# A change to a kernel

A Trainium2 kernel in raw Bass. Each change is traced through the code before it is run; then its result is given, and at the end why.

## The kernel

This version passes the check below. Parts that the changes do not touch are left out, as marked.

~~~python
from contextlib import ExitStack
import concourse.bass as bass
import numpy as np
from concourse import mybir
ALU = mybir.AluOpType
ACT = mybir.ActivationFunctionType
F32 = mybir.dt.float32
BF16 = mybir.dt.bfloat16
AX_X = mybir.AxisListType.X
RMAX = bass.bass_isa.ReduceOp.max
P = 128
B, N, D = 8, 1024, 128
NT = N // P
# ... lines 14 to 18 left out
G, GN, DH = 5, 25, 256
GROUPS = [list(range(25)), [0, 1, 2, 3, 4, 5, 6, 7, 8], [0, 9, 10, 11, 12, 13, 14],
# ... lines 21 to 23 left out
EPS = 1e-5
# ... lines 25 to 44 stand in the diff
    return ({key: 5 + n % 3 for n, key in enumerate(keys)},
            {key: keys[n - 3] if n >= 3 else None for n, key in enumerate(keys)})
BANK, BEFORE = bank_plan()
def build(nc, a):
    with ExitStack() as ctx:
# ... lines 50 to 73 left out
        maskall = sb("maskall", [P, B * NT])
# ... lines 75 to 78 left out
        xr = sb("xr", [P, NT, D])
        yr = sb("yr", [P, NT, D])
# ... lines 81 to 84 left out
        v0_all = sb("v0", [P, NT * H0 * (D0 + 1) + C0 - D0 - 1])
        v0 = v0_all[:, 0:NT * H0 * (D0 + 1)].rearrange("p (t h c) -> p t h c", t=NT, h=H0)
# ... lines 87 to 89 left out
        tB = sb("tB", [P, NT, H0])
        tE = sb("tE", [P, NT, H0])
        tmx = sb("tmx", [P, H0])
        tall = sb("tall", [P, H0])
# ... lines 94 to 108 left out
        h25 = oT[:, 0, 0:G * 2 * GN].rearrange("p (g n) -> p g n", g=G * 2)
        f25 = sb("f25", [GN, D])
        flata = ringa[:].rearrange("p a n -> p (a n)")
        sup1 = flata[0:GN, 0:G * DH]
        sup2 = flata[0:GN, 2 * N:2 * N + G * D]
        o25 = flata[0:GN, 3 * N:3 * N + G * D].rearrange("p (g d) -> p g d", g=G)
        adjb = sb("adjb", [P, 2, HALF])
        neg = sb("neg", [P, 2, N], BF16)
        negT = sb("negT", [P, NT, N], BF16)
        x3 = sb("x3", [P, NT, D])
        qk_all = sb("qk", [P, 2, H3 * N], BF16)
        qk = qk_all[0:KQ + 1].rearrange("p s (h n) -> p s h n", h=H3)
        qs, ks = qk[:, 0], qk[:, 1]
        ring = sb("ring", [P, SLOTS, N])
        flat = ring[:].rearrange("p a n -> p (a n)")
        parts = flat[:, 0:3 * N].bitcast(BF16).rearrange("p (s c n) -> p s c n", s=2, c=3)
        rest = ring[:, 3:5]
# ... lines 126 to 132 left out
        x3T, o3n = oz[:, 0], oz[:, 1].rearrange("p (t d) -> p t d", t=NT)
# ... lines 134 to 139 left out
        mrow = ring[0:B * NT, 6, 0:P]
# ... lines 141 to 161 left out
        mask_ok = signal("mask_ok")
# ... lines 163 to 167 left out
        nadjT_ok = signal("nadjT_ok")
# ... lines 169 to 201 left out
        s1_ok = signal("s1_ok")
# ... lines 203 to 205 left out
        negT_ok = signal("negT_ok", head=1)
# ... lines 207 to 218 left out
        neg_ok = signal("neg_ok", 2 * NT, head=2)
# ... lines 220 to 235 left out
        shift_in = signal("shift_in", 16)
# ... lines 237 to 239 left out
        oT3_ok = signal("oT3_ok", 2)
# ... lines 241 to 253 left out
        def at(eng, b, s, k):
            if isinstance(b, int):
                return PER[s] * b + k + HEAD[s]
            value = registers[eng]
            eng.reg_mul(value, b[0], PER[s])
            eng.reg_add(value, value, PER[s] * b[1] + k + HEAD[s])
            return value
# ... lines 261 to 276 left out
        def turns(eng, early, late):
# ... lines 278 to 287 stand in the diff
        def _(sp):
            def load(dst, src, **how):
                sp.dma_start(dst, src, **how).then_inc(weights_in, 16)
            for n, name in enumerate(names):
                load(raw[:, n, :], a[name])
            load(ident[:], a["ident"])
            load(gpair[:], a["gpair"])
            load(grow[:], a["grow"])
            sp.wait_ge(setup_g, 1)
            for h in range(H0):
                for half in range(2):
                    load(ablk[D0 * h:D0 * h + D0, H0 * half + h:H0 * half + h + 1],
                         a["L0_gnn_a"][h, D0 * half:D0 * half + D0].rearrange("(d o) -> d o", o=1))
            for n, name in enumerate(["L1_gnn_a1", "L1_gnn_a2", "L1_gnn_b"]):
                load(acol[:, n:n + 1], a[name].rearrange("(d o) -> d o", o=1))
            load(b1x[:, 0:D], a["L1_gnn_b"].rearrange("(o d) -> o d", o=1))
            load(attb, a["L1_gnn_att_b"].rearrange("(o d) -> o d", o=1))
            load(w2a[:].rearrange("p (g e) -> p g e", g=G), a["L2_gnn_W1"].rearrange("g d e -> d g e"))
            load(b2a[:], a["L2_gnn_b1"].rearrange("g (c e) -> e (g c)", e=P), allow_slow_non_contiguous=True)
            load(w2b[:].rearrange("p (g c) d -> p g c d", g=G), a["L2_gnn_W2"].rearrange("g (c e) d -> e g c d", e=P))
            load(b2b[:], a["L2_gnn_b2"].rearrange("(o g) d -> o (g d)", o=1))
            load(fus, a["L2_gnn_fusion_w"].rearrange("(o g) -> o g", o=1).broadcast_to([GN, G]))
            load(web[:], a["L3_gnn_W_e"].rearrange("h o -> o h").broadcast_to([P, H3]))
            load(mrow, a["nodemask"].rearrange("b (t p) -> (b t) p", p=P))
# ... lines 312 to 338 stand in the diff
                    sp.wait_ge(part3_ok, at(sp, b, part3_ok, side + 1))
                    sp.dma_start(parts_d[side].rearrange("c p n -> p c n"), parts[:, side]).then_inc(parts_out, 16)
                sp.wait_ge(parts_out, at(sp, b, parts_out, 32))
                for g in range(2):
                    heads = slice(4 * g, 4 * g + 4)
                    for side in range(2):
                        for t, pair in enumerate(TERMS):
# ... lines 346 to 368 stand in the diff
        @block.gpsimd
        def _(pool):
# ... lines 371 to 376 left out
            pool.wait_ge(setup_g, 6)
# ... lines 378 to 383 stand in the diff
                pool.wait_ge(agr_ok, at(pool, b, agr_ok, 1))
                pool.tensor_tensor(agr[:], a25[:].unsqueeze(1).broadcast_to([GN, G, GN]), gpair[:], ALU.mult)\
# ... lines 386 to 406 stand in the diff
                        pool.wait_ge(y0_ok, at(pool, b, y0_ok, 1))
                    pool.tensor_tensor(
                        eh.rearrange("p t (h d) -> p t h d", h=2),
# ... lines 410 to 418 stand in the diff
                        pool.wait_ge(adjb_in[half], at(pool, b, adjb_in[half], 16 * (t + 1)))
# ... lines 420 to 441 stand in the diff
            act.wait_ge(setup_v, 5)
# ... lines 443 to 446 left out
            def early(b):
                def root(layer):
                    act.wait_ge(ln_aggr, at(act, b, ln_aggr, NT * (layer + 1)))
# ... lines 450 to 560 stand in the diff
            steps = [0]
# ... lines 562 to 575 left out
            step(nc.vector.tensor_copy(maskall[:], banks(2, 1)[:, 0:B * NT]))
# ... lines 577 to 591 left out
                                                op0=ALU.mult, op1=ALU.mult))
# ... lines 593 to 633 stand in the diff
                                dve.wait_ge(c_ok, at(dve, b, c_ok, h + 1))
                            if m >= 2 and q == 0:
                                dve.wait_ge(pv0, at(dve, b, pv0, m - 1))
# ... lines 637 to 643 stand in the diff
                    dve.wait_ge(o0_ps, at(dve, b, o0_ps, g + 1))
# ... lines 645 to 647 left out
                    nc.vector.scalar_tensor_tensor(out=den[:, :, mine], in0=emp[:, :, mine], scalar=float(N),
# ... lines 649 to 654 stand in the diff
                    dve.wait_ge(den0_ok, at(dve, b, den0_ok, 2 * g + 2))
# ... lines 656 to 668 stand in the diff
                        "p (t n) -> p t n", t=k)[:, :, D]).then_inc(s2_ok, 1)
                dve.wait_ge(agr_ok, at(dve, b, agr_ok, 2))
                nc.vector.reduce_sum(deg[:, 0], agr[:], AX_X).then_inc(deg_ok, 1)
                dve.wait_ge(deg_ok, at(dve, b, deg_ok, 1))
# ... lines 673 to 679 stand in the diff
                dve.wait_ge(dinv_ok, at(dve, b, dinv_ok, 2))
# ... lines 681 to 684 left out
# ... lines 685 to 698 stand in the diff
# ... lines 699 to 709 left out
                for o, t in sums:
# ... lines 711 to 730 stand in the diff
                                            ALU.max, ALU.mult).then_inc(o25_ok, 1)
                dve.wait_ge(o25_ok, at(dve, b, o25_ok, G))
# ... lines 733 to 745 stand in the diff
                    dve.wait_ge(mx_ok, at(dve, b, mx_ok, max(k - 1, 0)))
                    dve.wait_ge(mxs_ps, at(dve, b, mxs_ps, k + 1)).then_inc(waits_alone, 1)
                    nc.vector.tensor_tensor_reduce(
# ... lines 749 to 768 stand in the diff
                dve.wait_ge(sh_ok, at(dve, b, sh_ok, 1))
# ... lines 770 to 778 stand in the diff
# ... lines 779 to 781 left out
# ... lines 782 to 804 stand in the diff
# ... lines 805 to 808 left out
            tr(banks(2, 1)[:, 0:B * NT], mrow, ident[0:B * NT, 0:B * NT]).then_inc(setup_t, 1)
# ... lines 810 to 819 left out
# ... lines 820 to 825 stand in the diff
                        if u >= 3:
                            pe.wait_ge(adjT_ok, at(pe, b, adjT_ok, u - 2))
                        for j in range(4):
# ... lines 829 to 852 stand in the diff
                        elif g == 1:
                            pe.wait_ge(y0_ok, at(pe, b, y0_ok, 1))
                        for half in range(2):
# ... lines 856 to 865 stand in the diff
                            for q in range(2):
                                first = (H0 * t + 2 * g + q) * (D0 + 1)
                                last = mm(banks(half, 1)[C0 * q:C0 * (q + 1)], v0_all[:, first:first + C0],
# ... lines 869 to 881 stand in the diff
                for _, bank, t, k in threes():
                    for i in range(k):
                        out = bank[:, i * (D + 1):(i + 1) * (D + 1)]
# ... lines 885 to 891 stand in the diff
# ... lines 892 to 894 left out
# ... lines 895 to 941 stand in the diff
                        reader = {"max": mx_ok, "score": p3_ok, "shift": shT_ok}[what]
# ... lines 943 to 948 left out
                def scores(k):
                    g, t, q, half = unit(k)
                    out, cols = free(("score", k)), slice(half * HALF, (half + 1) * HALF)
                    mm(out, identb[:], negT[:, t, cols], start=True, stop=False)
                    mm(out, ks[:, 4 * g + q, t * P:(t + 1) * P], qs[:, 4 * g + q, cols], start=False, stop=True)\
# ... lines 954 to 959 stand in the diff
# ... lines 960 to 963 left out
# ... lines 964 to 1024 stand in the diff
        'L3_gnn_W_k', 'L3_gnn_W_v', 'L3_gnn_W_e', 'L3_gnn_W_o']
def shape_constants():
    pair = np.zeros((GN, G, GN), np.float32)
    row = np.zeros((GN, G), np.float32)
    for g, nodes in enumerate(GROUPS):
        row[nodes, g] = 1.0
        pair[np.ix_(nodes, [g], nodes)] = 1.0
    return {"ident": np.eye(P, dtype=np.float32), "gpair": pair, "grow": row}
def kernel(**inputs):
# ... lines 1034 to 1044 left out
    aps["out"] = nc.dram_tensor("out_nodes", (B, N, D), F32, kind="ExternalOutput").ap()
    build(nc, aps)
    return _run(nc, [arrays], core_ids=[0]).results[0]["out_nodes"]
~~~

## The check

Each version is built for the chip and then run in the instruction-level simulator with its race detector on. The run must end, and the outputs must be finite and agree with the reference within bounds. A version can fail by a data race, a semaphore race, a deadlock, NaN or inf, wrong values, a read of memory that it has not written, or a refusal by the build. The simulator fills memory that was never written with NaN and refuses most reads of bytes that still belong to an earlier tile.

## Change 1, to the kernel above

~~~diff
--- before.py
+++ after.py
@@ -25,20 +25,23 @@
 TERMS = [(0, 0), (0, 1), (1, 0), (1, 1), (0, 2), (2, 0)]
 KQ = D3 * len(TERMS)
 SLOTS = 7
-A_STAGES = ([("adj", t) for t in range(NT)] + ["h0", "tB"]
-            + [s for g in range(2) for s in [("c", g)] + [("p0", g, t) for t in range(NT)] + [("o", g)]]
-            + ["ln0", "h1", "s1", "att1", "ln1", "sup1", "h25", "sup2", "o25", "ln2"])
-B_STAGES = (["x3", "qk", "parts", "stack"] + [("max", t) for t in range(NT)]
-            + ["shift"] + [s for g in range(2) for s in [("att", g, t) for t in range(NT)] + [("end", g)]]
-            + ["on", "z", "ln3"])
+A_STAGES = (["load"] + [("adj", t) for t in range(NT)] + ["h0", "h0x", "tall", "tB", "v0"]
+            + [s for g in range(2) for s in [("c", g, 0), ("c", g, 1)] + [("p0", g, t) for t in range(NT)]
+               + [("o", g), ("y0", g)]]
+            + ["mean0", "ln0", "h1", "s1"] + [("att1", t) for t in range(NT)] + ["y1", "mean1", "ln1", "x25", "sup1", "h25",
+               "sup2", "o25", "f25", "mean2", "ln2", "negT"])
+B_STAGES = (["x3", "x3T", "qk", "rest", "parts", "stack"] + [("max", t, c) for t in range(NT) for c in range(4)]
+            + ["shift", "shift row"]
+            + [s for g in range(2) for s in [("att", g, t, c) for t in range(NT) for c in range(2)] + [("end", g)]]
+            + ["o3", "on", "z", "mean3", "ln3"])
 def merged():
     order, a = [], 0
     for n in range(len(B_STAGES)):
-        order.append("B")
-        while a < (len(A_STAGES) - 1) * (n + 1) // len(B_STAGES):
-            order.append("A")
+        order.append(("B", B_STAGES[n]))
+        while a < (len(A_STAGES) - 2) * (n + 1) // len(B_STAGES):
+            order.append(("A", A_STAGES[a]))
             a += 1
-    return order + ["A"]
+    return order + [("A", s) for s in A_STAGES[a:]]
 ORDER = merged()
 def bank_plan():
     keys = [("max", k) for k in range(16 * NT)] + [("shift", 0)] + [("score", k) for k in range(16 * NT)]
@@ -278,10 +281,12 @@
             for _ in early(0):
                 pass
             with eng.Fori(0, B - 1) as r:
-                stages = {"A": early((r, 1)), "B": late((r, 0))}
-                left = {"A": list(A_STAGES), "B": list(B_STAGES)}
-                for which in ORDER:
-                    assert next(stages[which]) == left[which].pop(0)
+                work = {"A": early((r, 1)), "B": late((r, 0))}
+                coming = {which: next(work[which]) for which in work}
+                for which, stage in ORDER:
+                    if coming[which] == stage:
+                        coming[which] = next(work[which], None)
+                assert coming == {"A": None, "B": None}
             for _ in late(B - 1):
                 pass
         @block.sync
@@ -312,27 +317,27 @@
             for s in (adjT_ps, agr_ok, ln_ok, negT_ok, neg_ok, mx_ok, sc_ps, y3_ok, stored, *stack_in):
                 sp.wait_ge(setup_v, SETUP_V).then_inc(s, HEAD[s])
             def early(b):
+                yield "load"
                 sp.wait_ge(ln_ok, at(sp, b, ln_ok, 0))
                 sp.dma_start(xr[:], of(x_d, b)).then_inc(x_in, 16)
                 for t in range(NT):
+                    yield "adj", t
                     sp.wait_ge(adjT_ps, at(sp, b, adjT_ps, 2 * t - 2))
                     sp.wait_ge(agr_ok, at(sp, b, agr_ok, 1 if t >= 2 else 0))
                     sp.dma_start(adja[:, t % 2], of(a["adj"], b)[t * P:(t + 1) * P]).then_inc(adja_in[t % 2], 16)
-                    yield "adj", t
-                for s in A_STAGES[NT:]:
-                    yield s
             def late(b):
+                yield "x3"
                 def load_adj(t):
                     for half in range(2):
                         sp.wait_ge(neg_ok, at(sp, b, neg_ok, 2 * t + half - 1))
                         sp.dma_start(adjb[:, half], of(a["adj"], b)[t * P:(t + 1) * P, half * HALF:(half + 1) * HALF])\
                             .then_inc(adjb_in[half], 16)
                 load_adj(0)
-                yield "x3"
+                yield "qk"
                 load_adj(1)
-                yield "qk"
+                yield "parts"
                 load_adj(2)
-                yield "parts"
+                yield "stack"
                 for g in range(2):
                     sp.wait_ge(stack_in[g], at(sp, b, stack_in[g], 0))
                 for side in range(2):
@@ -346,23 +351,16 @@
                             sp.dma_start(qk[D3 * t:D3 * t + D3, side, heads, :],
                                          parts_d[side, pair[side]].rearrange("(h d) n -> d h n", h=H3)[:, heads])\
                                 .then_inc(stack_in[g], 16)
-                yield "stack"
-                for t in range(NT):
+                for t in range(NT):
+                    yield "max", t, 0
                     if t + 3 < NT:
                         load_adj(t + 3)
-                    yield "max", t
+                yield "shift row"
                 sp.wait_ge(shT_ok, at(sp, b, shT_ok, 1))
                 sp.dma_start(qs[KQ:KQ + 1].rearrange("o h (t n) -> o (h t) n", n=P), shT[:]).then_inc(shift_in, 16)
-                yield "shift"
-                for g in range(2):
-                    for t in range(NT):
-                        yield "att", g, t
-                    yield "end", g
-                yield "on"
-                yield "z"
+                yield "ln3"
                 sp.wait_ge(ln3_ok, at(sp, b, ln3_ok, NT))
                 sp.dma_start(of(out_d, b), o3n).then_inc(stored, 16)
-                yield "ln3"
             turns(sp, early, late)
             sp.wait_ge(stored, at(sp, B, stored, 0))
         W_ALL = 16 * (len(names) + 3 + 2 * H0 + 3 + 1 + 1 + 4 + 2 + 1)
@@ -378,6 +376,7 @@
             pool.memset(v3[:, :, :, D3:D3 + 1], 1.0).then_inc(setup_g, 1)
             pool.wait_ge(setup_v, SETUP_V)
             def early(b):
+                yield "adj", 0
                 pool.wait_ge(adja_in[0], at(pool, b, adja_in[0], 16))
                 pool.wait_ge(ln_ok, at(pool, b, ln_ok, 0))
                 pool.tensor_tensor(a25[:], adja[0:GN, 0, 0:GN], ident[0:GN, 0:GN], ALU.add).then_inc(agr_ok, 1)
@@ -386,21 +385,17 @@
                     .then_inc(agr_ok, 1)
                 first = b * NT if isinstance(b, int) else (b[0] + b[1]) * NT
                 pool.tensor_copy(msk[:], maskall[:, bass.ds(first, NT)]).then_inc(mask_ok, 1)
-                for t in range(NT):
-                    yield "adj", t
-                yield "h0"
+                yield "tall"
                 pool.wait_ge(tmax_ok, at(pool, b, tmax_ok, 1)).then_inc(waits_alone, 1)
                 pool.partition_all_reduce(tall[:], tmx[:], P, RMAX).then_inc(tall_ok, 1)
+                yield "v0"
                 pool.wait_ge(tBE_ok, at(pool, b, tBE_ok, 2))
                 pool.wait_ge(h0_ok, at(pool, b, h0_ok, 3))
                 pool.tensor_tensor(v0[:, :, :, 0:D0], hx[:, :, 0:D].rearrange("p t (h d) -> p t h d", h=H0),
                                    tB[:].unsqueeze(3).broadcast_to([P, NT, H0, D0]), ALU.mult).then_inc(v0_ok, 1)
                 pool.tensor_copy(v0[:, :, :, D0:D0 + 1], tB[:].unsqueeze(3)).then_inc(v0_ok, 1)
-                yield "tB"
                 for g in range(2):
-                    yield "c", g
-                    for t in range(NT):
-                        yield "p0", g, t
+                    yield "y0", g
                     pool.wait_ge(emp_ok, at(pool, b, emp_ok, g + 1))
                     pool.wait_ge(hsum_ok, at(pool, b, hsum_ok, 1))
                     if g == 1:
@@ -410,9 +405,6 @@
                         emp[:, :, 2 * g:2 * g + 2].unsqueeze(3).broadcast_to([P, NT, 2, D0]),
                         hsum[:, C0 * g:C0 * g + C0].rearrange("p (h d) -> p h d", h=2).unsqueeze(1)
                         .broadcast_to([P, NT, 2, D0]), ALU.mult).then_inc(eh_ok, 1)
-                    yield "o", g
-                for s in A_STAGES[A_STAGES.index("ln0"):]:
-                    yield s
             def late(b):
                 def mask(t):
                     for half in range(2):
@@ -420,22 +412,19 @@
                         pool.wait_ge(mx_ok, at(pool, b, mx_ok, 2 * H3 * max(t - 1, 0))).then_inc(waits_alone, 1)
                         pool.tensor_scalar(neg[:, t % 2, half * HALF:(half + 1) * HALF], adjb[:, half], -1.0, BIG,
                                            ALU.add, ALU.mult).then_inc(neg_ok, 1)
+                yield "x3"
                 mask(0)
-                yield "x3"
+                yield "qk"
                 mask(1)
-                yield "qk"
+                yield "parts"
                 for side in range(2):
                     pool.wait_ge(part2_ok, at(pool, b, part2_ok, side + 1))
                     pool.tensor_tensor(parts[:, side, 2], rest[:, side], parts[:, side, 1], ALU.subtract)\
                         .then_inc(part3_ok, 1)
-                yield "parts"
-                yield "stack"
-                for t in range(NT):
+                for t in range(NT):
+                    yield "max", t, 3
                     if t + 2 < NT:
                         mask(t + 2)
-                    yield "max", t
-                for s in B_STAGES[B_STAGES.index("shift"):]:
-                    yield s
             turns(pool, early, late)
         @block.scalar
         def _(act):
@@ -450,111 +439,108 @@
                     nc.scalar.activation(sd[:], mv[:, :, 1], ACT.Sqrt, bias=epst[:, 0:1]).then_inc(ln_root, 1)
                 act.wait_ge(negT_ok, at(act, b, negT_ok, 0))
                 for t in range(NT):
+                    yield "adj", t
                     for part in range(2):
                         u = 2 * t + part
                         act.wait_ge(adjT_ps, at(act, b, adjT_ps, u + 1))
                         copy(adjT[:, 4 * part:4 * part + 4, t * P:(t + 1) * P],
                              banks(u % 3, 1).rearrange("p (j n) -> p j n", j=4), adjT_ok)
-                    yield "adj", t
+                yield "h0"
                 act.wait_ge(xT_ps, at(act, b, xT_ps, 1))
                 copy(xT[:], banks(0, 2), xT_ok)
+                yield "h0x"
                 act.wait_ge(t_ok, at(act, b, t_ok, 3))
                 for _, bank, t, k in threes():
                     copy(hx[:, t:t + k, 0:D],
                          bank[:, 0:k * (D + H0)].rearrange("p (t n) -> p t n", t=k)[:, :, 0:D], h0_ok)
-                yield "h0"
+                yield "v0"
                 act.wait_ge(hsum_ps, at(act, b, hsum_ps, 1))
                 copy(hsum[:], banks(2, 1)[:, 0:D], hsum_ok)
                 act.wait_ge(td_ok, at(act, b, td_ok, 1))
                 nc.scalar.activation(tB[:], tt[:], ACT.Exp, scale=0.2).then_inc(tBE_ok, 1)
                 nc.scalar.activation(tE[:], tt[:], ACT.Exp, scale=0.8).then_inc(tBE_ok, 1)
-                yield "tB"
                 for g in range(2):
                     for q in range(2):
+                        yield "c", g, q
                         act.wait_ge(c_relu, at(act, b, c_relu, 2 * g + q + 1))
                         nc.scalar.activation(cs[:, q], cs[:, q], ACT.Exp, scale=-0.8).then_inc(c_ok, 1)
-                    yield "c", g
-                    for t in range(NT):
-                        yield "p0", g, t
+                    yield "o", g
                     act.wait_ge(pv0, at(act, b, pv0, NT * (g + 1)))
                     copy(oT[:, g], banks(0, 2), oT0_ok)
-                    yield "o", g
+                yield "mean0"
                 root(0)
-                yield "ln0"
+                yield "h1"
                 act.wait_ge(xT_ps, at(act, b, xT_ps, 2))
                 copy(xT[:], banks(0, 2), xT_ok)
                 act.wait_ge(s2_ok, at(act, b, s2_ok, 3))
                 for _, bank, t, k in threes():
                     copy(hx[:, t:t + k, 0:D],
                          bank[:, 0:k * (D + 1)].rearrange("p (t n) -> p t n", t=k)[:, :, 0:D], h1_ok)
-                yield "h1"
+                yield "s1"
                 act.wait_ge(s1_ps, at(act, b, s1_ps, 1))
                 copy(cs[:, 0], banks(0, 2), s1_ok)
                 act.wait_ge(deg_ok, at(act, b, deg_ok, 3))
                 nc.scalar.activation(deg[:, 3], deg[:, 2], ACT.Sqrt).then_inc(degroot_ok, 1)
-                yield "s1"
-                act.wait_ge(s1_ok, at(act, b, s1_ok, 1))
-                for t in range(NT):
+                for t in range(NT):
+                    yield "att1", t
+                    if t == 0:
+                        act.wait_ge(s1_ok, at(act, b, s1_ok, 1))
                     if t >= 2:
                         act.wait_ge(p1_ok, at(act, b, p1_ok, t - 1))
                     nc.scalar.activation(oT[:, t % 2], cs[:, 0], ACT.Sigmoid, bias=s2[:, t:t + 1]).then_inc(sig_ok, 1)
-                yield "att1"
+                yield "mean1"
                 root(1)
-                yield "ln1"
+                yield "x25"
                 act.wait_ge(x25_ps, at(act, b, x25_ps, 1))
                 copy(x25T[:], banks(0, 1)[:, 0:GN], x25_ok)
+                yield "sup1"
                 act.wait_ge(sup1_ps, at(act, b, sup1_ps, 1))
                 copy(sup1, banks(0, 3)[0:GN, 0:G * DH], sup1_ok)
-                yield "sup1"
-                yield "h25"
+                yield "sup2"
                 act.wait_ge(sup2_ps, at(act, b, sup2_ps, 1))
                 copy(sup2, banks(1, 2)[0:GN, 0:G * D], sup2_ok)
-                yield "sup2"
-                yield "o25"
+                yield "mean2"
                 root(2)
-                yield "ln2"
             def late(b):
+                yield "x3T"
                 act.wait_ge(x3T_ps, at(act, b, x3T_ps, 1))
                 copy(x3T, banks(3, 2), x3T_ok)
-                yield "x3"
+                yield "qk"
                 for side, scale in enumerate([0.25, 1.0]):
                     act.wait_ge(qk_ps, at(act, b, qk_ps, side + 1))
                     copy(parts[:, side, 0], banks(5 - 2 * side, 2), part1_ok, scale)
+                yield "rest"
                 for side in range(2):
                     act.wait_ge(rest_ok, at(act, b, rest_ok, side + 1))
                     copy(parts[:, side, 1], rest[:, side], part2_ok)
-                yield "qk"
+                yield "parts"
                 act.wait_ge(v_ps, at(act, b, v_ps, 1))
                 copy(v3[:, :, :, 0:D3], banks(5, 2).rearrange("p (t h d) -> p t h d", t=NT, h=H3), v3_ok)
-                yield "parts"
-                yield "stack"
-                for t in range(NT):
-                    yield "max", t
+                yield "shift"
                 act.wait_ge(shT_ps, at(act, b, shT_ps, 1))
                 copy(shT[:], banks(BANK["shift", 0], 1)[0:H3 * NT, 0:P], shT_ok)
-                yield "shift"
                 for g in range(2):
                     for t in range(NT):
                         for k in range(8 * (NT * g + t), 8 * (NT * g + t + 1)):
+                            if k % 4 == 0:
+                                yield "att", g, t, k % 8 // 4
                             n, half = k // 2, k % 2
                             act.wait_ge(sc_ps, at(act, b, sc_ps, k + 1))
                             if n >= SLOTS and half == 0:
                                 act.wait_ge(pv3, at(act, b, pv3, (n - SLOTS) // 4 + 1))
                             nc.scalar.activation(ring[:, n % SLOTS, half * HALF:(half + 1) * HALF],
                                                  banks(BANK["score", k], 1), ACT.Exp).then_inc(p3_ok, 1)
-                        yield "att", g, t
+                    yield "end", g
                     act.wait_ge(pv3, at(act, b, pv3, NT * (g + 1)))
                     if g == 1:
                         act.wait_ge(stored, at(act, b, stored, 0))
                     copy(oz[:, g], banks(3, 2), oT3_ok)
-                    yield "end", g
+                yield "on"
                 act.wait_ge(onT_ps, at(act, b, onT_ps, 1))
                 copy(oz[:, 0], banks(3, 2), onT_ok)
-                yield "on"
-                yield "z"
+                yield "mean3"
                 act.wait_ge(ln3_aggr, at(act, b, ln3_aggr, NT))
                 nc.scalar.activation(sd3[:], mv3[:, :, 1], ACT.Sqrt, bias=epst[:, 0:1]).then_inc(ln3_root, 1)
-                yield "ln3"
             turns(act, early, late)
         @block.vector
         def _(dve):
@@ -593,41 +579,41 @@
             step(nc.vector.memset(qk[KQ:KQ + 1, :], 1.0))
             assert steps[0] == SETUP_V
             def early(b):
-                def norm(layer, src, out):
+                def means(layer, src):
                     for t in range(NT):
                         nc.vector.bn_stats(stats[:, t], src[:, t]).then_inc(ln_stats, 1)
                     dve.wait_ge(ln_stats, at(dve, b, ln_stats, NT * (layer + 1))).then_inc(waits_alone, 1)
                     for t in range(NT):
                         nc.vector.bn_aggr(mv[:, t], stats[:, t]).then_inc(ln_aggr, 1)
+                def norm(layer, src, out):
                     dve.wait_ge(ln_root, at(dve, b, ln_root, layer + 1))
                     nc.vector.reciprocal(sd[:], sd[:]).then_inc(ln_rec, 1)
                     dve.wait_ge(ln_rec, at(dve, b, ln_rec, layer + 1))
                     for t in range(NT):
                         nc.vector.tensor_scalar(out[:, t], src[:, t], mv[:, t, 0:1], sd[:, t:t + 1],
                                                 ALU.subtract, ALU.mult).then_inc(ln_ok, 1)
-                for t in range(NT):
-                    yield "adj", t
+                yield "h0"
                 dve.wait_ge(h0_ps, at(dve, b, h0_ps, 1))
                 for _, bank, t, k in threes():
                     nc.vector.tensor_copy(tt[:, t:t + k], bank[:, 0:k * (D + H0)].rearrange(
                         "p (t n) -> p t n", t=k)[:, :, D:D + H0]).then_inc(t_ok, 1)
                 dve.wait_ge(t_ok, at(dve, b, t_ok, 3))
                 nc.vector.reduce_max(tmx[:], tt[:].rearrange("p t h -> p h t"), AX_X).then_inc(tmax_ok, 1)
-                yield "h0"
+                yield "tall"
                 dve.wait_ge(tall_ok, at(dve, b, tall_ok, 1))
                 nc.vector.tensor_tensor(tt[:], tt[:], tall[:].unsqueeze(1).broadcast_to([P, NT, H0]), ALU.subtract)\
                     .then_inc(td_ok, 1)
-                yield "tB"
                 for g in range(2):
                     for q in range(2):
+                        yield "c", g, q
                         h = 2 * g + q
                         dve.wait_ge(s0_ps, at(dve, b, s0_ps, h + 1))
                         nc.vector.tensor_scalar(cs[:, q], banks(0, 2), tall[:, h:h + 1], 0.0, ALU.add, ALU.max)\
                             .then_inc(c_relu, 1)
-                    yield "c", g
                     if g == 0:
                         dve.wait_ge(tBE_ok, at(dve, b, tBE_ok, 2))
                     for t in range(NT):
+                        yield "p0", g, t
                         for q in range(2):
                             m, h = NT * g + t, 2 * g + q
                             if t == 0:
@@ -637,7 +623,7 @@
                             nc.vector.scalar_tensor_tensor(
                                 out=ringa[:, 2 * (m % 2) + q], in0=cs[:, q], scalar=tE[:, t, h:h + 1], in1=adjT[:, t],
                                 op0=ALU.max, op1=ALU.mult).then_inc(p0_ok, 1)
-                        yield "p0", g, t
+                    yield "o", g
                     O0 = tiles(0).rearrange("p t (h c) -> p t h c", c=C0)
                     mine = slice(2 * g, 2 * g + 2)
                     y4 = yr[:, :, C0 * g:C0 * g + C0].rearrange("p t (h d) -> p t h d", h=2)
@@ -649,6 +635,7 @@
                                                    in1=O0[:, :, :, D0], op0=ALU.mult, op1=ALU.add).then_inc(den0_ok, 1)
                     dve.wait_ge(den0_ok, at(dve, b, den0_ok, 2 * g + 1))
                     nc.vector.reciprocal(den[:, :, mine], den[:, :, mine]).then_inc(den0_ok, 1)
+                    yield "y0", g
                     dve.wait_ge(eh_ok, at(dve, b, eh_ok, g + 1))
                     nc.vector.tensor_tensor(y4, O0[:, :, :, 0:D0], eh.rearrange("p t (h d) -> p t h d", h=2),
                                             ALU.add).then_inc(y0_ok, 1)
@@ -656,13 +643,15 @@
                     dve.wait_ge(y0_ok, at(dve, b, y0_ok, 2 * g + 1))
                     nc.vector.tensor_tensor(y4, y4, den[:, :, mine].unsqueeze(3).broadcast_to([P, NT, 2, D0]), ALU.mult)\
                         .then_inc(y0_ok, 1)
-                    yield "o", g
+                yield "mean0"
                 dve.wait_ge(x_in, at(dve, b, x_in, 16))
                 dve.wait_ge(y0_ok, at(dve, b, y0_ok, 4))
                 nc.vector.tensor_tensor(yr[:], yr[:], xr[:], ALU.add).then_inc(y0_ok, 1)
                 dve.wait_ge(y0_ok, at(dve, b, y0_ok, 5))
+                means(0, yr)
+                yield "ln0"
                 norm(0, yr, xr)
-                yield "ln0"
+                yield "h1"
                 dve.wait_ge(h1_ps, at(dve, b, h1_ps, 1))
                 for _, bank, t, k in threes():
                     nc.vector.tensor_copy(s2[:, t:t + k], bank[:, 0:k * (D + 1)].rearrange(
@@ -673,7 +662,7 @@
                 nc.vector.tensor_scalar(deg[:, 1], deg[:, 0], 0.0, None, ALU.is_equal).then_inc(deg_ok, 1)
                 dve.wait_ge(deg_ok, at(dve, b, deg_ok, 2))
                 nc.vector.tensor_tensor(deg[:, 2], deg[:, 0], deg[:, 1], ALU.add).then_inc(deg_ok, 1)
-                yield "h1"
+                yield "s1"
                 dve.wait_ge(degroot_ok, at(dve, b, degroot_ok, 1))
                 nc.vector.reciprocal(deg[:, 2], deg[:, 3]).then_inc(dinv_ok, 1)
                 nc.vector.tensor_scalar(deg[:, 0], deg[:, 1], -1.0, 1.0, ALU.mult, ALU.add).then_inc(dinv_ok, 1)
@@ -685,14 +674,16 @@
                 dve.wait_ge(nadjT_ps, at(dve, b, nadjT_ps, 1))
                 nc.vector.tensor_tensor(nT[:], banks(2, 1)[0:GN, 0:G * GN].rearrange("p (g n) -> p g n", g=G), dinv,
                                         ALU.mult).then_inc(nadjT_ok, 1)
-                yield "s1"
-                dve.wait_ge(mask_ok, at(dve, b, mask_ok, 1))
-                for t in range(NT):
+                for t in range(NT):
+                    yield "att1", t
+                    if t == 0:
+                        dve.wait_ge(mask_ok, at(dve, b, mask_ok, 1))
                     dve.wait_ge(sig_ok, at(dve, b, sig_ok, t + 1))
                     if t >= 4:
                         dve.wait_ge(pv1, at(dve, b, pv1, t - 3))
                     nc.vector.scalar_tensor_tensor(out=ringa[:, t % 4], in0=oT[:, t % 2], scalar=msk[:, t:t + 1],
                                                    in1=adjT[:, t], op0=ALU.mult, op1=ALU.mult).then_inc(p1_ok, 1)
+                yield "y1"
                 dve.wait_ge(pv1, at(dve, b, pv1, NT))
                 sums = [(bank[:, 0:k * (D + 1)].rearrange("p (t n) -> p t n", t=k), slice(t, t + k))
                         for _, bank, t, k in threes()]
@@ -711,20 +702,20 @@
                     nc.vector.tensor_tensor(yr[:, t], o[:, :, 0:D],
                                             fac[:, t].unsqueeze(2).broadcast_to([P, t.stop - t.start, D]), ALU.mult)\
                         .then_inc(y1_ok, 1)
-                yield "att1"
+                yield "mean1"
                 dve.wait_ge(y1_ok, at(dve, b, y1_ok, 3))
                 nc.vector.tensor_tensor(yr[:], yr[:], xr[:], ALU.add).then_inc(y1_ok, 1)
                 dve.wait_ge(y1_ok, at(dve, b, y1_ok, 4))
+                means(1, yr)
+                yield "ln1"
                 norm(1, yr, xr)
-                yield "ln1"
-                yield "sup1"
+                yield "h25"
                 dve.wait_ge(h25_ps, at(dve, b, h25_ps, 1))
                 nc.vector.tensor_tensor(h25, banks(0, 1)[:, 0:2 * G * GN].rearrange("p (g n) -> p g n", n=GN),
                                         b2a[:].unsqueeze(2).broadcast_to([P, 2 * G, GN]), ALU.add).then_inc(h25_ok, 1)
                 dve.wait_ge(h25_ok, at(dve, b, h25_ok, 1))
                 nc.vector.tensor_scalar(h25, h25, 0.0, None, ALU.max).then_inc(h25_ok, 1)
-                yield "h25"
-                yield "sup2"
+                yield "o25"
                 dve.wait_ge(o25_ps, at(dve, b, o25_ps, 1))
                 for g in range(G):
                     nc.vector.tensor_scalar(o25[:, g], banks(0, 2)[0:GN, g * D:(g + 1) * D], 0.0, gw[:, g:g + 1],
@@ -733,13 +724,15 @@
                 nc.vector.tensor_reduce(f25[:], o25[:].rearrange("p g d -> p d g"), AX_X, ALU.add).then_inc(o25_ok, 1)
                 dve.wait_ge(o25_ok, at(dve, b, o25_ok, G + 1))
                 nc.vector.tensor_tensor(xr[0:GN, 0], xr[0:GN, 0], f25[:], ALU.add).then_inc(o25_ok, 1)
-                yield "o25"
+                yield "mean2"
                 dve.wait_ge(o25_ok, at(dve, b, o25_ok, G + 2))
+                means(2, xr)
+                yield "ln2"
                 dve.wait_ge(y3_ok, at(dve, b, y3_ok, 0))
                 norm(2, xr, x3)
+                yield "negT"
                 dve.wait_ge(sc_ps, at(dve, b, sc_ps, 0))
                 nc.vector.tensor_scalar(negT[:], adjT[:], -1.0, BIG, ALU.add, ALU.mult).then_inc(negT_ok, 1)
-                yield "ln2"
             def late(b):
                 def maximum(k):
                     t, h, half = max_unit(k)
@@ -749,20 +742,20 @@
                         out=junk[:, k % 2], in0=banks(BANK["max", k], 1), in1=neg[:, t % 2, half * HALF:(half + 1) * HALF],
                         scale=1.0, scalar=-3e38, op0=ALU.add, op1=ALU.max,
                         accum_out=mx[:, half, h, t:t + 1]).then_inc(mx_ok, 1)
-                yield "x3"
+                yield "qk"
                 for side, scale in enumerate([0.25, 1.0]):
                     dve.wait_ge(part1_ok, at(dve, b, part1_ok, side + 1))
                     nc.vector.scalar_tensor_tensor(out=rest[:, side], in0=banks(5 - 2 * side, 2), scalar=scale,
                                                    in1=parts[:, side, 0], op0=ALU.mult, op1=ALU.subtract)\
                         .then_inc(rest_ok, 1)
-                yield "qk"
-                yield "parts"
-                yield "stack"
-                for t in range(NT):
-                    dve.wait_ge(neg_ok, at(dve, b, neg_ok, 2 * t + 2))
+                for t in range(NT):
                     for k in range(2 * H3 * t, 2 * H3 * (t + 1)):
+                        if k % 4 == 0:
+                            yield "max", t, k % 16 // 4
+                        if k % 16 == 0:
+                            dve.wait_ge(neg_ok, at(dve, b, neg_ok, 2 * t + 2))
                         maximum(k)
-                    yield "max", t
+                yield "shift"
                 wb = web[:].unsqueeze(2).broadcast_to([P, H3, NT])
                 dve.wait_ge(mx_ok, at(dve, b, mx_ok, 2 * H3 * NT))
                 nc.vector.tensor_tensor(sh[:], mx[:, 0], mx[:, 1], ALU.max).then_inc(sh_ok, 1)
@@ -770,9 +763,7 @@
                 nc.vector.tensor_tensor(sh[:], sh[:], wb, ALU.add).then_inc(sh_ok, 1)
                 dve.wait_ge(sh_ok, at(dve, b, sh_ok, 2))
                 nc.vector.tensor_tensor(sh[:], wb, sh[:], ALU.subtract).then_inc(sh_ok, 1)
-                yield "shift"
-                for s in B_STAGES[B_STAGES.index("shift") + 1:B_STAGES.index("on")]:
-                    yield s
+                yield "o3"
                 for g in range(2):
                     O3 = tiles(3 + 2 * g).rearrange("p t (h c) -> p t h c", c=C3)
                     heads = slice(4 * g, 4 * g + 4)
@@ -782,23 +773,23 @@
                     nc.vector.tensor_tensor(
                         o3n[:, :, C0 * g:C0 * g + C0].rearrange("p t (h d) -> p t h d", h=4), O3[:, :, :, 0:D3],
                         den3[:, :, heads].unsqueeze(3).broadcast_to([P, NT, 4, D3]), ALU.mult).then_inc(on_ok, 1)
-                yield "on"
+                yield "z"
                 dve.wait_ge(z_ps, at(dve, b, z_ps, 1))
                 nc.vector.tensor_tensor(o3n, tiles(5), x3[:], ALU.add).then_inc(y3_ok, 1)
-                yield "z"
+                yield "mean3"
                 dve.wait_ge(y3_ok, at(dve, b, y3_ok, 1))
                 for t in range(NT):
                     nc.vector.bn_stats(stat3[:, t], o3n[:, t]).then_inc(ln3_stats, 1)
                 dve.wait_ge(ln3_stats, at(dve, b, ln3_stats, NT)).then_inc(waits_alone, 1)
                 for t in range(NT):
                     nc.vector.bn_aggr(mv3[:, t], stat3[:, t]).then_inc(ln3_aggr, 1)
+                yield "ln3"
                 dve.wait_ge(ln3_root, at(dve, b, ln3_root, 1))
                 nc.vector.reciprocal(sd3[:], sd3[:]).then_inc(ln3_rec, 1)
                 dve.wait_ge(ln3_rec, at(dve, b, ln3_rec, 1))
                 for t in range(NT):
                     nc.vector.tensor_scalar(o3n[:, t], o3n[:, t], mv3[:, t, 0:1], sd3[:, t:t + 1],
                                             ALU.subtract, ALU.mult).then_inc(ln3_ok, 1)
-                yield "ln3"
             turns(dve, early, late)
         @block.tensor
         def _(pe):
@@ -820,6 +811,7 @@
             def early(b):
                 pe.wait_ge(ln_ok, at(pe, b, ln_ok, 0))
                 for i in range(NT):
+                    yield "adj", i
                     pe.wait_ge(adja_in[i % 2], at(pe, b, adja_in[i % 2], 16 * (i // 2 + 1)))
                     for part in range(2):
                         u = 2 * i + part
@@ -829,24 +821,25 @@
                             c = (4 * part + j) * P
                             last = tr(banks(u % 3, 1)[:, j * P:(j + 1) * P], adja[:, i % 2, c:c + P], ident[:])
                         last.then_inc(adjT_ps, 1)
-                    yield "adj", i
+                yield "h0"
                 pe.wait_ge(x_in, at(pe, b, x_in, 16))
                 pe.wait_ge(adjT_ok, at(pe, b, adjT_ok, 2 * NT))
                 turn_x(0, xr, xT_ps)
+                yield "h0x"
                 pe.wait_ge(xT_ok, at(pe, b, xT_ok, 1))
                 for _, bank, t, k in threes():
                     for i in range(k):
                         last = mm(bank[:, i * (D + H0):(i + 1) * (D + H0)], xT[:, (t + i) * P:(t + i + 1) * P], w0x[:],
                                   start=True, stop=True)
                 last.then_inc(h0_ps, 1)
-                yield "h0"
+                yield "tB"
                 pe.wait_ge(h0_ok, at(pe, b, h0_ok, 3))
                 for t in range(NT):
                     last = mm(banks(2, 1)[:, 0:D], ones[:], hx[:, t, 0:D], start=(t == 0), stop=(t == NT - 1))
                 last.then_inc(hsum_ps, 1)
-                yield "tB"
                 for g in range(2):
                     for q in range(2):
+                        yield "c", g, q
                         h = 2 * g + q
                         if q == 1:
                             pe.wait_ge(c_relu, at(pe, b, c_relu, h))
@@ -856,10 +849,10 @@
                             last = mm(banks(half, 1), w0s[:, h], xT[:, half * HALF:(half + 1) * HALF],
                                       start=True, stop=True)
                         last.then_inc(s0_ps, 1)
-                    yield "c", g
                     pe.wait_ge(c_relu, at(pe, b, c_relu, 2 * g + 2))
                     pe.wait_ge(v0_ok, at(pe, b, v0_ok, 2))
                     for t in range(NT):
+                        yield "p0", g, t
                         m = NT * g + t
                         pe.wait_ge(p0_ok, at(pe, b, p0_ok, 2 * (m + 1)))
                         for half in range(2):
@@ -869,13 +862,12 @@
                                           ringa[:, 2 * (m % 2) + q, half * HALF:(half + 1) * HALF],
                                           start=(t == 0), stop=(t == NT - 1))
                         last.then_inc(pv0, 1)
-                        yield "p0", g, t
+                    yield "o", g
                     pe.wait_ge(oT0_ok, at(pe, b, oT0_ok, g + 1)).then_inc(waits_alone, 1)
                     for t in range(NT):
                         last = tr(tiles(0)[:, t], oT[:, g, t * P:(t + 1) * P], ident[:])
                     last.then_inc(o0_ps, 1)
-                    yield "o", g
-                yield "ln0"
+                yield "h1"
                 pe.wait_ge(ln_ok, at(pe, b, ln_ok, NT))
                 turn_x(0, xr, xT_ps)
                 pe.wait_ge(xT_ok, at(pe, b, xT_ok, 2))
@@ -885,7 +877,7 @@
                         mm(out, ones[0:1, :], b1x[:], start=True, stop=False)
                         last = mm(out, xT[:, (t + i) * P:(t + i + 1) * P], w1x[:], start=False, stop=True)
                 last.then_inc(h1_ps, 1)
-                yield "h1"
+                yield "s1"
                 pe.wait_ge(s2_ok, at(pe, b, s2_ok, 3))
                 pe.wait_ge(h1_ok, at(pe, b, h1_ok, 3))
                 for half in range(2):
@@ -895,47 +887,47 @@
                 for g in range(G):
                     last = tr(banks(2, 1)[0:GN, g * GN:(g + 1) * GN], nadj[:, g], ident[0:GN, 0:GN])
                 last.then_inc(nadjT_ps, 1)
-                yield "s1"
-                pe.wait_ge(s1_ok, at(pe, b, s1_ok, 1))
-                pe.wait_ge(nadjT_ok, at(pe, b, nadjT_ok, 1))
                 for j in range(NT):
+                    yield "att1", j
+                    if j == 0:
+                        pe.wait_ge(s1_ok, at(pe, b, s1_ok, 1))
+                        pe.wait_ge(nadjT_ok, at(pe, b, nadjT_ok, 1))
                     pe.wait_ge(p1_ok, at(pe, b, p1_ok, j + 1))
                     for _, bank, t, k in threes():
                         for i in range(k):
                             last = mm(bank[:, i * (D + 1):(i + 1) * (D + 1)], ringa[:, j % 4, (t + i) * P:(t + i + 1) * P],
                                       hx[:, j], start=(j == 0 and i == 0), stop=(j == NT - 1), skip_group_check=True)
                     last.then_inc(pv1, 1)
-                yield "att1"
-                yield "ln1"
+                yield "x25"
                 pe.wait_ge(ln_ok, at(pe, b, ln_ok, 2 * NT)).then_inc(waits_alone, 1)
                 tr(banks(0, 1)[:, 0:GN], xr[0:GN, 0], ident[0:GN, 0:GN]).then_inc(x25_ps, 1)
+                yield "sup1"
                 pe.wait_ge(x25_ok, at(pe, b, x25_ok, 1))
                 for c in range(0, G * DH, HALF):
                     w = min(HALF, G * DH - c)
                     last = mm(banks(0, 3)[0:GN, c:c + w], x25T[:], w2a[:, c:c + w], start=True, stop=True)
                 last.then_inc(sup1_ps, 1)
-                yield "sup1"
+                yield "h25"
                 pe.wait_ge(sup1_ok, at(pe, b, sup1_ok, 1)).then_inc(waits_alone, 1)
                 for n in range(2 * G):
                     last = mm(banks(0, 1)[:, n * GN:(n + 1) * GN], sup1[:, n * P:(n + 1) * P], nT[:, n // 2],
                               start=True, stop=True)
                 last.then_inc(h25_ps, 1)
-                yield "h25"
+                yield "sup2"
                 pe.wait_ge(h25_ok, at(pe, b, h25_ok, 2))
                 for n in range(2 * G):
                     last = mm(banks(1, 2)[0:GN, n // 2 * D:(n // 2 + 1) * D], h25[:, n], w2b[:, n],
                               start=(n % 2 == 0), stop=(n % 2 == 1))
                 last.then_inc(sup2_ps, 1)
-                yield "sup2"
+                yield "o25"
                 pe.wait_ge(sup2_ok, at(pe, b, sup2_ok, 1)).then_inc(waits_alone, 1)
                 for g in range(G):
                     out = banks(0, 2)[0:GN, g * D:(g + 1) * D]
                     mm(out, ones[0:1, 0:GN], b2b[:, g * D:(g + 1) * D], start=True, stop=False)
                     last = mm(out, nT[:, g], sup2[:, g * D:(g + 1) * D], start=False, stop=True)
                 last.then_inc(o25_ps, 1)
-                yield "o25"
-                yield "ln2"
             def late(b):
+                yield "x3"
                 def free(key):
                     if BEFORE[key]:
                         what, k = BEFORE[key]
@@ -954,6 +946,8 @@
                         .then_inc(sc_ps, 1)
                 def values(m):
                     g, t = m // NT, m % NT
+                    if m == NT:
+                        pe.wait_ge(oT3_ok, at(pe, b, oT3_ok, 1))
                     pe.wait_ge(p3_ok, at(pe, b, p3_ok, 8 * (m + 1)))
                     for half in range(2):
                         for q in range(4):
@@ -964,61 +958,60 @@
                     last.then_inc(pv3, 1)
                 pe.wait_ge(ln_ok, at(pe, b, ln_ok, 3 * NT))
                 turn_x(3, x3, x3T_ps)
-                yield "x3"
+                yield "qk"
                 pe.wait_ge(x3T_ok, at(pe, b, x3T_ok, 1))
                 for side in range(2):
                     for half in range(2):
                         last = mm(banks(5 - 2 * side + half, 1), wT[:, side], x3T[:, half * HALF:(half + 1) * HALF],
                                   start=True, stop=True)
                     last.then_inc(qk_ps, 1)
-                yield "qk"
+                yield "parts"
                 pe.wait_ge(rest_ok, at(pe, b, rest_ok, 1))
                 for t in range(NT):
                     last = mm(banks(5, 2)[:, t * P:(t + 1) * P], x3T[:, t * P:(t + 1) * P], wT[:, 2], start=True, stop=True)
                 last.then_inc(v_ps, 1)
-                yield "parts"
-                yield "stack"
                 pe.wait_ge(v3_ok, at(pe, b, v3_ok, 1))
                 pe.wait_ge(rest_ok, at(pe, b, rest_ok, 2))
                 for g in range(2):
                     pe.wait_ge(stack_in[g], at(pe, b, stack_in[g], PER[stack_in[g]]))
                 for t in range(NT):
                     for k in range(2 * H3 * t, 2 * H3 * (t + 1)):
+                        if k % 4 == 0:
+                            yield "max", t, k % 16 // 4
                         for_max(k)
-                    yield "max", t
+                yield "shift"
                 bank = free(("shift", 0))
                 pe.wait_ge(sh_ok, at(pe, b, sh_ok, 3)).then_inc(waits_alone, 1)
                 tr(bank[0:H3 * NT, 0:P], sh[:].rearrange("p h t -> p (h t)"), ident[:]).then_inc(shT_ps, 1)
-                yield "shift"
-                pe.wait_ge(shift_in, at(pe, b, shift_in, 16))
-                pe.wait_ge(negT_ok, at(pe, b, negT_ok, 1))
                 for g in range(2):
-                    if g == 1:
-                        pe.wait_ge(oT3_ok, at(pe, b, oT3_ok, 1))
                     for t in range(NT):
                         for k in range(8 * (NT * g + t), 8 * (NT * g + t + 1)):
+                            if k % 4 == 0:
+                                yield "att", g, t, k % 8 // 4
+                            if k == 0:
+                                pe.wait_ge(shift_in, at(pe, b, shift_in, 16))
+                                pe.wait_ge(negT_ok, at(pe, b, negT_ok, 1))
                             scores(k)
                         if t >= 1:
                             values(NT * g + t - 1)
-                        yield "att", g, t
+                    yield "end", g
                     values(NT * g + NT - 1)
-                    yield "end", g
+                yield "o3"
                 pe.wait_ge(oT3_ok, at(pe, b, oT3_ok, 2))
                 pe.wait_ge(p3_ok, at(pe, b, p3_ok, 16 * NT))
                 for g in range(2):
                     for t in range(NT):
                         last = tr(tiles(3 + 2 * g)[:, t], oz[:, g, t * P:(t + 1) * P], ident[:])
                     last.then_inc(o3_ps, 1)
+                yield "on"
                 pe.wait_ge(on_ok, at(pe, b, on_ok, 2))
                 turn_x(3, o3n, onT_ps)
-                yield "on"
+                yield "z"
                 pe.wait_ge(onT_ok, at(pe, b, onT_ok, 1))
                 for t in range(NT):
                     last = mm(banks(5, 2)[:, t * P:(t + 1) * P], oz[:, 0, t * P:(t + 1) * P], wT[:, 3],
                               start=True, stop=True)
                 last.then_inc(z_ps, 1)
-                yield "z"
-                yield "ln3"
             turns(pe, early, late)
 _INS = ['x', 'adj', 'nodemask', 'L0_gnn_W', 'L0_gnn_a', 'L1_gnn_W', 'L1_gnn_b', 'L1_gnn_a1', 'L1_gnn_a2',
         'L1_gnn_att_b', 'L2_gnn_W1', 'L2_gnn_b1', 'L2_gnn_W2', 'L2_gnn_b2', 'L2_gnn_fusion_w', 'L3_gnn_W_q',
~~~

### Trace

1. Hunks in order.
- Stage lists and `merged()`: finer stages; ORDER now holds (which, stage) pairs, with two A stages left for the end.
- `turns`: each engine advances a generator only when its next stage name matches.
- SP: `yield` now precedes the work it names; adj loads, `load_adj` (buffer `adjb`, semaphores `neg_ok`, `adjb_in`), stack, shift row.
- Pool: `mask(t + 2)` goes under `("max", t, 3)`; `tall`, `v0`, `y0` get their own stages.
- Scalar: stages renamed and split; bodies kept.
- Vector: `norm` split into `means` and `norm`; the maxima split in four per t; the `neg_ok` wait moves under `k % 16 == 0`.
- Tensor: max and att split; the `oT3_ok` wait moves into `values`; the `shift_in` and `negT_ok` waits move under `k == 0`.

2. Do the lists and the assertion agree? A has 1+8+5+24+4+8+6+6 = 62 stages, B has 6+32+2+34+5 = 79. Every engine's yields must be a subsequence. SP: load, adj 0..7; x3, qk, parts, stack, (max,t,0), shift row, ln3. Pool: (adj,0), tall, v0, y0 twice; x3, qk, parts, (max,t,3). Scalar ends with mean2 and mean3, vector with negT and ln3, tensor with o25 and z. All keep list order, so `assert coming == {"A": None, "B": None}` holds.

3. Where do the A stages fall? After B number n (from 0) there have been floor(60(n+1)/79) of them.
- n=0: 0. n=1: 1 (load). n=2: 2 (adj 0). n=3: 3 (adj 1). n=4: 3. n=5: 4 (adj 2).
- n=6, which is (max,0,0): 5, so adj 3 follows it. n=7, (max,0,1): 6, adj 4. n=8: 6. n=9, (max,0,3): 7, adj 5.
- n=78: 60, then ln2 and negT.

Thus A work now stands between the quarters of one t. Previously the whole of max t was one stage with no A work inside it.

4. Priming runs the code before each first yield. Scalar waits for `negT_ok` at (r,1), k=0, that is, batch r's negT. Tensor waits for `ln_ok` of batch r. For r=0 both are produced by `early(0)`, which runs whole before the loop, so priming does not block.

5. The stages before max. SP x3 runs `load_adj(0)`, with a target within the head and earlier batches. Pool x3 runs `mask(0)`. SP qk runs `load_adj(1)`, needing `mask(0)`; pool qk runs `mask(1)`; SP parts runs `load_adj(2)`, needing `mask(1)`. All their producers come earlier in ORDER or in the same stage. Tensor's `stack_in` wait sits at the end of its parts code (n=4), one stage before SP's stack (n=5). With no A stage between n=4 and n=5, SP reaches the stack after pool's `part3_ok`, which depends on rest from n=3. Nothing there needs tensor work beyond parts, so this early wait is met.

6. SP at (max,0,0). The lines are `yield "max", t, 0`, then `load_adj(t + 3)`, with t=0 giving `load_adj(3)`. Its first line is `sp.wait_ge(neg_ok, at(sp, b, neg_ok, 2 * t + half - 1))` with t=3, half=0: k=5, so the target is 16b+5+2. `mask(0)` and `mask(1)` give four increments beyond the head and earlier batches. The fifth is the first half of `mask(2)`. Who issues that, and when?

7. Pool issues `mask(2)` under `yield "max", t, 3` with t=0, at n=9. It waits for `adjb_in[half]` at 48, met by `load_adj(2)`, and for `pool.wait_ge(mx_ok, at(pool, b, mx_ok, 2 * H3 * max(t - 1, 0)))` with t=2: 2·8·1 = 16 maxima of this batch. The value H3=8 agrees with the `16 * NT` max keys in `bank_plan`. The head is added by `at` and supplied at setup, so 16 real maxima are needed. SP is therefore held until vector finishes k=0..15, which spans n=6 to n=9.

8. Can vector finish k=0..15 while SP is held? Each `maximum(k)` waits for `mxs_ps` at k+1 from tensor's `for_max(k)`. Tensor issues k=0..3 under (max,0,0). Its next stage in ORDER is A's adj 3, and only then (max,0,1) with k=4..7.

9. Tensor under adj 3: `pe.wait_ge(adja_in[i % 2], at(pe, b, adja_in[i % 2], 16 * (i // 2 + 1)))` with i=3 asks `adja_in[1]` for 32 in this batch, the second load of that slot. The first is adj 1. The second is SP's `sp.dma_start(adja[:, t % 2], ...)` with t=3, which SP issues under `("adj", 3)`. That stage follows (max,0,0) in ORDER, so on SP it stands behind the wait of step 6.

10. Could another path supply these counts? `adja_in[1]` is incremented only by SP's adj loads in the printed code. A sequencer takes its instructions in order, and the Trainium skill says of DMA that semaphore waits are held on the issuing sequencer before dispatch, so load 3 cannot pass SP's blocked wait. TensorE's reorder window, as the skill's matmul page puts it, pulls only weight loads ahead while matmuls stay in program order, so `for_max(4)` cannot pass adj 3 either.

11. The cycle: SP waits for `neg_ok` from pool's `mask(2)`; pool waits for 16 `mx_ok` from vector; vector stops at k=4 for `mxs_ps`; tensor stops in adj 3 for `adja_in[1]`; SP has not issued that load. This is in the first loop trip (r=0) and depends on no timing.

12. Remaining places. Later trips of max: t=1 has adj 6 after n=10 and adj 7 after n=11, the same shape. From t=2 on, A has left the adj loads, so SP's held wait would hurt nobody. The moved `oT3_ok` wait in `values` at m == NT precedes the first overwrite of banks 3 and 4 by group 1, so it still guards that accumulation. The `neg_ok` wait at `k % 16 == 0` still precedes the first maximum of each t. Vector's ln2 and negT come after all of B, so their `y3_ok` and `sc_ps` waits follow their producers.

13. Weighing. The cycle of step 11 is certain on every schedule and is met in the first loop trip; no race or bad value was found before it. The forecast is that the run stops in a deadlock in iteration r=0, with SP at `load_adj(3)` and tensor at adj 3.

Verdict before the run: it deadlocks (chance of passing: 3 in 100).

### Result

The version deadlocked.

~~~text
DeadlockException: Deadlock detected!
simulate(): machine quiescent with 6 timeline(s) still parked — deadlock:
  Core 0: PE waits for SP, SP waits for PL, PL waits for DVE, DVE waits for PE.
  The program has branches, so an instruction said to be still to come may never run.
  Core 0: PE is stuck at I-8202 (FusedRegOps, just before kernel.py:822): adja_in_1 (Sem107) is 80 and must be >= 96. SP I-187 (DMACopy, kernel.py:327) adds 16 on each pass of its loop, and SP is stuck in that loop at I-7497; 3 more instructions would add to it.
  Core 0: SP is stuck at I-7497 (FusedRegOps, just before kernel.py:333): neg_ok (Sem170) is 6 and must be >= 7. PL I-514 (TensorScalarPtr, kernel.py:413) adds 1 on each pass of its loop, and PL is stuck in that loop at I-569; 31 more instructions would add to it.
  Core 0: PL is stuck at I-569 (EventSemaphore, just before kernel.py:413): mx_ok (Sem184) is 5 and must be >= 17. DVE I-8576 (ISA, kernel.py:741) adds 1 on each pass of its loop, and DVE is stuck in that loop at I-2441; 255 more instructions would add to it.
  Core 0: DVE is stuck at I-2441 (EventSemaphore, just before kernel.py:741): mxs_ps (Sem183) is 4 and must be >= 5. PE I-4748 (Matmult, kernel.py:939) adds 1 on each pass of its loop, and PE is stuck in that loop at I-8202; 255 more instructions would add to it.
  Core 0: ACT is stuck at I-888 (Activation, kernel.py:435): adjT_ps (Sem109) is 25 and must be >= 26. PE I-4689 (Matmult, kernel.py:822) adds 1 on each pass of its loop, and PE is stuck in that loop at I-8202; 15 more instructions would add to it.
~~~

## Trying a fix

Step 11 has it: PE's adja_in_1 80 against 96, SP's neg_ok 6/7, PL's mx_ok 5/17, DVE's mxs_ps 4/5. SP's load belongs at (max,t,3). Same slip: vector's "h0" awaits tensor's "h0x" across (max,2,0), where for_max(35) likely needs max 32; move it too.

~~~diff
--- before.py
+++ after.py
@@ -353,5 +353,5 @@
                                 .then_inc(stack_in[g], 16)
                 for t in range(NT):
-                    yield "max", t, 0
+                    yield "max", t, 3
                     if t + 3 < NT:
                         load_adj(t + 3)
@@ -593,5 +593,5 @@
                         nc.vector.tensor_scalar(out[:, t], src[:, t], mv[:, t, 0:1], sd[:, t:t + 1],
                                                 ALU.subtract, ALU.mult).then_inc(ln_ok, 1)
-                yield "h0"
+                yield "h0x"
                 dve.wait_ge(h0_ps, at(dve, b, h0_ps, 1))
                 for _, bank, t, k in threes():
~~~

At (max,t,3), mask(t + 2) and its 16(t + 1) maxima need only loads issued earlier, so SP can wait there while adj 3 and adj 4 are already loaded. Vector reaches max 32 before waiting for h0_ps. Both moved stages still precede their consumers, and no count or buffer changes. The remaining risk is a left-out wait or another cross-stage dependency. Chance of passing: 90 in 100.

The patched version passed the check.

The run confirms that both hunks together end the reported ring and pass; no chip ran the patched version. It does not prove the `yield "h0x"` hunk alone, whose cycle rests partly on the left-out body of `for_max` and is marked likely. The patch cures: it reorders issue and drops no wait. One consumer does not come in a later stage, as the try has it: scalar's wait for `t_ok` stands in the same "h0x" stage as vector's copies, which do not wait for it. SP gives up its earlier slot for `load_adj(t + 3)`, whose wait for `mask(t + 2)` stood anyway. By the merged order, SP could also issue that load under the next block's `("max", t + 1, 0)`; that was not run.

## Why change 1 failed

An engine's later instructions cannot pass its blocked wait, so a wait deadlocks when its producer needs, directly or through other engines, work that stands behind that wait on the waiting engine. Here that work is SP's adj load 3, which stands between SP's wait and pool's `mask(2)` in the merged order. The rule comes from the code and the message.

In the passing kernel all of max t was one stage, so no A work fell inside it.

The second hunk likely removes another cycle, not run alone: h0 follows `("max", 1, 3)` and h0x follows `("max", 2, 0)`. Vector under "h0" would wait for work that tensor issues under "h0x", behind a bank that vector has yet to free (`keys[n - 3]`).

The Trainium skill's DMA page says the issuing sequencer holds a DMA's wait; that a chip would hang too is inferred and was not run.

The trace in hindsight. Steps 8 to 11 decided it, with step 3's placing of adj 3 after n=6. Recounted, 62 and 79 stages hold. The result settles the SP, pool, vector, tensor ring. The trace's survey in step 12 left out vector's "h0" wait on `h0_ps` against tensor's "h0x"; the patched version moves that yield. Whether that wait alone deadlocks was not run. The body of `for_max`, the value of H3 and the definitions of `mx_ok` and `adja_in` are left out of the print, so steps 7 to 9 took them on inference; the message agrees with them.

To carry over. When interleaved stages are split finer, list for each engine the waits inside each new stage. Where a producer stands in a later stage than its wait, check that it needs nothing, directly or through other engines, that the waiting engine issues behind that wait, walking the merged order with real counts. A wait ahead of its producer is harmless otherwise, as tensor's `stack_in` wait in step 5 is.
